# A change to a kernel

A Trainium2 kernel in Tile for eight cores. Each change is traced through the code before it is run; then its result is given, and at the end why.

## The inputs

From the reference program:

~~~python
kernel_name = 'mk_prb_d1_jaxref_r4_564115'
~~~

The reference program's inputs, by name, type and shape, before any split over the cores:

~~~text
L0_attn_x: bfloat16 [8, 1024, 256]
L0_attn_Wq: bfloat16 [256, 256]
L0_attn_bq: bfloat16 [256]
L0_attn_Wk: bfloat16 [256, 256]
L0_attn_bk: bfloat16 [256]
L0_attn_Wv: bfloat16 [256, 256]
L0_attn_bv: bfloat16 [256]
L0_attn_Wo: bfloat16 [256, 256]
L0_attn_bo: bfloat16 [256]
L0_attn_g1: bfloat16 [256]
L0_attn_b1: bfloat16 [256]
L0_attn_W1: bfloat16 [256, 1024]
L0_attn_c1: bfloat16 [1024]
L0_attn_W2: bfloat16 [1024, 256]
L0_attn_c2: bfloat16 [256]
L0_attn_g2: bfloat16 [256]
L0_attn_b2: bfloat16 [256]
L0_ffn_gate_w: bfloat16 [8, 256]
L0_ffn_expert_w: bfloat16 [8, 256, 256]
~~~

## The kernel

This version passes the check below.

~~~python
import ml_dtypes
import numpy as np
from concourse import bass, mybir
from concourse.libnrt import (
    PhysicalAddress,
    get_dma_mask_from_physical,
    logical_to_physical_core_id,
)
BF = mybir.dt.bfloat16
F32 = mybir.dt.float32
I32 = mybir.dt.int32
U32 = mybir.dt.uint32
ALU = mybir.AluOpType
ACTF = mybir.ActivationFunctionType
AX = mybir.AxisListType
S, D, H, HD, FFN, E, NT = 1024, 256, 16, 16, 1024, 8, 8
WIN = 160
PAD = 64
EPS = 1e-5
RANGE = 60
PRO = (64, 0)
def input_shard_spec():
    return {"L0_attn_x": (("core_a", "core_b", "hbm"), None, None)}
def _tables(nc):
    p = np.arange(128)[:, None]
    c = np.arange(32)[None, :]
    first = np.zeros((128, 128), np.float32)
    first[0] = 1.0
    tab = np.concatenate(
        [
            np.eye(128),
            c >= p % 32,
            c <= p % 32,
            first,
            np.broadcast_to(E - np.arange(E), (128, E)),
            (p % 64) // 16 == np.arange(4)[None, :],
            p < np.arange(128)[None, :],
            np.ones((128, 128)),
            np.broadcast_to(128 * np.arange(8), (128, 8)),
            np.broadcast_to(128 * np.tril(np.ones((8, 8)), -1).reshape(-1), (128, 64)),
            np.broadcast_to(np.arange(16), (128, 16)),
        ],
        axis=1,
    )
    return nc.inline_tensor(tab.astype(ml_dtypes.bfloat16), name="tab")
def _band(nc):
    d = np.arange(640)[None, :] - 256 - np.arange(128)[:, None]
    return nc.inline_tensor(np.where(np.abs(d) <= 64, 0.0, -1e30).astype(ml_dtypes.bfloat16), name="band")
def kernel(tc, ins, outs):
    nc = tc.nc
    out = outs[0]
    x = ins["L0_attn_x"]
    V, A, P, PE, SP = nc.vector, nc.scalar, nc.gpsimd, nc.tensor, nc.sync
    from contextlib import ExitStack
    es = ExitStack()
    with es:
        cp = es.enter_context(tc.sbuf_pool(name="const", bufs=1))
        wk = es.enter_context(tc.sbuf_pool(name="work", bufs=3))
        ps_s = es.enter_context(tc.psum_pool(name="ps_s", bufs=2))
        ps_m = es.enter_context(tc.psum_pool(name="ps_m", bufs=2))
        ps_av = es.enter_context(tc.psum_pool(name="ps_av", bufs=2))
        ET = mybir.EngineType
        es_ms = ExitStack()
        es_ms.enter_context(tc.manual_schedule(engines={ET.Pool, ET.SP, ET.PE}))
        def ct(shape, dt, name):
            return cp.tile(shape, dt, name=name)
        def zero(eng, ap):
            eng.memset(ap.bitcast(F32), 0.0)
        xt = ct([128, NT, D], BF, "xt")
        xv = x[:, :, :].rearrange("o (t p) d -> p (o t) d", p=128)
        tab = ct([128, 676], BF, "tabb")
        A.dma_start(out=tab[:], in_=_tables(nc)[:, :])
        for c in range(4):
            SP.dma_start(out=xt[:, 2 * c : 2 * c + 2, :], in_=xv[:, 2 * c : 2 * c + 2, :])
        def load_w(name, kt, n, eng):
            t = ct([128, kt, n], BF, name)
            eng.dma_start(out=t[:], in_=ins[name][:, :].rearrange("(k p) n -> p k n", p=128))
            return t
        ident = tab[:, 0:128]
        tri = tab[:, 128:192].rearrange("p (a c) -> p a c", a=2)
        firstrow = tab[:, 192:320]
        etab = tab[:, 320:328]
        upper = tab[:, 332:460]
        ones = tab[:, 460:588]
        thr = tab[:, 588:596]
        below = tab[:, 596:660].rearrange("p (e f) -> p e f", f=E)
        slot = tab[:, 660:676]
        Wk = load_w("L0_attn_Wk", 2, D, A)
        Wq = load_w("L0_attn_Wq", 2, D, A)
        Wv = load_w("L0_attn_Wv", 2, D, SP)
        def load_pp(name, k):
            t = ct([128, k], BF, name + "_b")
            SP.dma_start(out=t[:], in_=ins[name][:].rearrange("(k p) -> p k", p=128))
            return t
        def load_bc(name):
            t = ct([128, D], BF, name + "_r")
            SP.dma_start(out=t[:], in_=ins[name][:].partition_broadcast(128))
            return t
        def load_row(name):
            t = ct([1, D], BF, name + "_r")
            SP.dma_start(out=t[:], in_=ins[name][:].unsqueeze(0))
            return t
        bqb = load_pp("L0_attn_bq", 2)
        Wo = load_w("L0_attn_Wo", 2, D, SP)
        bvb = load_pp("L0_attn_bv", 2)
        bo = load_row("L0_attn_bo")
        gw = ct([E, D], BF, "gw")
        SP.dma_start(out=gw[:], in_=ins["L0_ffn_gate_w"][:, :])
        ew = ct([128, E, 2, D], BF, "ew")
        ewv = ins["L0_ffn_expert_w"][:, :, :].rearrange("e (f p) h -> p e f h", p=128)
        for c in range(2):
            SP.dma_start(out=ew[:, 4 * c : 4 * c + 4], in_=ewv[:, 4 * c : 4 * c + 4])
        W1 = load_w("L0_attn_W1", 2, FFN, SP)
        b1b = load_pp("L0_attn_b1", 2)
        g1b = load_pp("L0_attn_g1", 2)
        c1b = load_pp("L0_attn_c1", 8)
        c2 = load_row("L0_attn_c2")
        b1r = load_row("L0_attn_b1")
        b2 = load_bc("L0_attn_b2")
        g2 = load_bc("L0_attn_g2")
        W2 = load_w("L0_attn_W2", 8, D, SP)
        kx = ct([128, 2, 2, 16, 4, 32], BF, "kx")
        vs = ct([128, 4, NT, 4, 17], BF, "vs")
        vbdf = [ct([128, 4352], BF, f"vbd{hf}") for hf in range(2)]
        vbd = [v[:].rearrange("p (i s t g d) -> p i s t g d", i=4, s=4, t=4, g=4) for v in vbdf]
        qT = ct([128, 2, S + 2 * PAD], BF, "qT")
        nhalf = ct([128, 8], F32, "nhalf")
        epst = ct([128, 1], F32, "epst")
        sel = ct([128, 4], F32, "sel")
        bq = ct([128, 2], F32, "bq")
        g1 = ct([128, 2], F32, "g1")
        c1 = ct([128, 8], F32, "c1")
        xn = ct([128, NT, D], BF, "xn")
        xnT = ct([128, 2, S], BF, "xnT")
        es_at = ExitStack()
        atp = es_at.enter_context(tc.sbuf_pool(name="attn", bufs=1))
        NPT = 4
        PT = [atp.tile([128, 2, 4, 576], BF, name=f"PT{i}") for i in range(NPT)]
        wz = ct([128, 512], BF, "wz")
        zero(V, wz[:])
        P.memset(epst[:], EPS)
        P.memset(nhalf[:], -0.5)
        dummy = ct([128, 4], F32, "dummy")
        A.activation(dummy[:, 0:1], epst[:], ACTF.Sqrt)
        zero(P, qT[:, :, 0:PAD])
        zero(P, qT[:, :, PAD + S :])
        zero(P, vbdf[0][:])
        P.memset(vs[:, :, :, :, 16:17], 1.0)
        P.tensor_copy(sel[:], tab[:, 328:332])
        zero(P, vbdf[1][:])
        P.tensor_copy(bq[:], bqb[:])
        for t in PT:
            zero(P, t[:, 0, :, 0:64])
            zero(P, t[:, 0, :, 224:352])
            zero(P, t[:, 1, :, 160:288])
            zero(P, t[:, 1, :, 448:512])
        P.tensor_copy(g1[:], g1b[:])
        P.tensor_copy(c1[:], c1b[:])
        cb1 = ct([128, D], BF, "cb1")
        zero(P, cb1[:])
        P.tensor_tensor(out=cb1[0:1, :], in0=c2[:], in1=b1r[:], op=ALU.add)
        NJ = 15
        xs = nc.dram_tensor("xs", [NJ * 128, D], BF)
        ys = nc.dram_tensor("ys", [NJ * 128, D], BF)
        SP.dma_start(out=xs[:, :].rearrange("(j p) d -> p j d", p=128),
                     in_=wz[:, 0:D].unsqueeze(1).to_broadcast([128, NJ, D]))
        wps = ps_av.tile([128, 512], F32, name="av")
        for n in range(26):
            PE.matmul(wps[:], lhsT=wz[:, 0:128], rhs=wz[:], start=True, stop=True)
        mv0 = [wk.tile([128, 2, 2], F32, name=f"mv0{c}") for c in range(4)]
        sds = {}
        def ln0_stats(c):
            for j in range(2):
                st = wk.tile([128, 6], F32, name="st0")
                V.bn_stats(out=st[:], in_=xt[:, 2 * c + j, :])
                V.bn_aggr(out=mv0[c][:, j, :], in_=st[:])
            sds[c] = wk.tile([128, 2], F32, name="sd")
            A.activation(sds[c][:], mv0[c][:, :, 1], ACTF.Sqrt, bias=epst[:])
            if c == 3:
                A.activation(dummy[:, 2:4], sds[c][:], ACTF.Exp, scale=-1.0)
        def ln0_apply(c):
            V.reciprocal(out=mv0[c][:, :, 1], in_=sds[c][:])
            tp = ps_m.tile([128, 2, 256], BF, name="mm")
            for j in range(2):
                t = 2 * c + j
                V.tensor_scalar(
                    out=xn[:, t, :], in0=xt[:, t, :], scalar1=mv0[c][:, j, 0:1], scalar2=mv0[c][:, j, 1:2],
                    op0=ALU.subtract, op1=ALU.mult,
                )
                for k in range(2):
                    PE.transpose(
                        tp[:, k, 128 * j : 128 * j + 128],
                        xn[:, t, 128 * k : 128 * k + 128], ident,
                    )
            A.copy(xnT[:, :, 256 * c : 256 * c + 256], tp[:])
        def proj(hf, pts=(0, 1)):
            cs = slice(512 * hf, 512 * hf + 512)
            for pt in pts:
                pk = ps_s.tile([128, 2, 512], F32, name="s")
                for w, W in enumerate((Wk, Wq)):
                    for k in range(2):
                        PE.matmul(pk[:, w], lhsT=W[:, k, 128 * pt : 128 * pt + 128],
                                  rhs=xnT[:, k, cs], start=k == 0, stop=k == 1)
                kT = wk.tile([128, 16, 32], BF, name="kT")
                A.copy(kT[:].rearrange("p b j -> p (b j)"), pk[:, 0])
                for i in range(4):
                    V.tensor_scalar_mul(kx[:, hf, pt, :, i, :], kT[:], sel[:, i : i + 1])
                qo = qT[:, pt, PAD + 512 * hf : PAD + 512 * hf + 512]
                A.activation(qo, pk[:, 1], ACTF.Identity, bias=bq[:, pt : pt + 1])
        def vproj(t):
            pv = ps_av.tile([128, 4, 4, 16], F32, name="av")
            for k in range(2):
                PE.matmul(pv[:], lhsT=xnT[:, k, 128 * t : 128 * t + 128],
                          rhs=Wv[:, k, :].rearrange("p (g i d) -> p i g d", g=4, i=4),
                          start=k == 0, stop=k == 1)
            if t % 2:
                A.copy(vs[:, :, t, :, 0:16], pv[:])
            else:
                V.tensor_copy(vs[:, :, t, :, 0:16], pv[:])
        vdram = [nc.dram_tensor(f"vdram{hf}", [128, 1088], BF) for hf in range(2)]
        def vspread(hf):
            ts = slice(4 * hf, 4 * hf + 4)
            SP.dma_start(out=vdram[hf].rearrange("p (i t n) -> p i t n", i=4, t=4),
                         in_=vs[:, :, ts].rearrange("p i t g d -> p i t (g d)"))
            for i in range(4):
                SP.dma_start(
                    out=vbd[hf][32 * i : 32 * i + 32, i].rearrange("j s t g d -> j s (t g d)"),
                    in_=vdram[hf].rearrange("(s j) (i n) -> j i s n", s=4, i=4)[:, i])
        gT = ct([128, 2, E], BF, "gT")
        oh = ct([128, NT + 1, E], BF, "oh")
        P.memset(oh[:, NT, :], 0.0)
        posi = ct([128, NT], U32, "posi")
        tei = ct([1, 16], I32, "tei")
        xsb = ct([128, NJ, D], BF, "xsb")
        def gate_transpose():
            gp = ps_m.tile([128, 2, E], BF, name="mm")
            for k in range(2):
                PE.transpose(gp[:, k, :], gw[:, 128 * k : 128 * k + 128], ident[0:E, 0:E])
            A.copy(gT[:], gp[:])
        def gate_scores():
            sc = ps_m.tile([128, NT, E], F32, name="mm")
            for t in range(NT):
                for k in range(2):
                    PE.matmul(sc[:, t, :], lhsT=xnT[:, k, 128 * t : 128 * t + 128], rhs=gT[:, k, :],
                              start=k == 0, stop=k == 1)
            scs = wk.tile([128, NT, E], F32, name="scs")
            V.tensor_copy(scs[:], sc[:])
            mx = wk.tile([128, NT], F32, name="mx")
            V.tensor_reduce(out=mx[:], in_=scs[:], axis=AX.X, op=ALU.max)
            eq = wk.tile([128, NT, E], F32, name="eq")
            eb = etab.unsqueeze(1).to_broadcast([128, NT, E])
            V.tensor_tensor(out=eq[:], in0=scs[:], in1=mx[:].unsqueeze(2).to_broadcast([128, NT, E]), op=ALU.is_ge)
            V.tensor_tensor(out=eq[:], in0=eq[:], in1=eb, op=ALU.mult)
            code = wk.tile([128, NT], F32, name="code")
            V.tensor_reduce(out=code[:], in_=eq[:], axis=AX.X, op=ALU.max)
            V.tensor_tensor(out=oh[:, 0:NT, :], in0=code[:].unsqueeze(2).to_broadcast([128, NT, E]), in1=eb, op=ALU.is_equal)
        def gate_sort():
            rk = ps_m.tile([128, NT + 1, E], F32, name="mm")
            PE.matmul(rk[:], lhsT=upper, rhs=oh[:], start=True, stop=False)
            for t in range(NT):
                PE.matmul(rk[:, t + 1 :, :], lhsT=ones, rhs=oh[:, t : t + 1, :].to_broadcast([128, NT - t, E]),
                          start=False, stop=t == NT - 1)
            rks = wk.tile([128, NT + 1, E], F32, name="rks")
            V.tensor_copy(rks[:], rk[:])
            w = wk.tile([128, 16, E], F32, name="gw0")
            tl = wk.tile([128, E], F32, name="tl")
            V.tensor_tensor(out=w[:, 0:E, :], in0=rks[:, NT, :].unsqueeze(2).to_broadcast([128, E, 8]),
                            in1=thr.unsqueeze(1).to_broadcast([128, E, 8]), op=ALU.is_gt)
            V.tensor_reduce(out=tl[:], in_=w[:, 0:E, :], axis=AX.X, op=ALU.add)
            bs = wk.tile([128, E], F32, name="bs")
            V.tensor_tensor(out=w[:, 0:E, :], in0=below, in1=tl[:].unsqueeze(1).to_broadcast([128, E, E]), op=ALU.mult)
            V.tensor_reduce(out=bs[:], in_=w[:, 0:E, :], axis=AX.X, op=ALU.add)
            po = wk.tile([128, NT, E], F32, name="po")
            V.tensor_tensor(out=po[:], in0=rks[:, 0:NT, :], in1=bs[:].unsqueeze(1).to_broadcast([128, NT, E]), op=ALU.add)
            V.tensor_tensor(out=po[:], in0=po[:], in1=oh[:, 0:NT, :], op=ALU.mult)
            pos = wk.tile([128, NT], F32, name="pos")
            V.tensor_reduce(out=pos[:], in_=po[:], axis=AX.X, op=ALU.add)
            V.tensor_copy(posi[:], pos[:])
            sent = []
            for t in range(NT):
                d = P.indirect_dma_start(
                    out=xs[:, :], out_offset=bass.IndirectOffsetOnAxis(ap=posi[:, t : t + 1], axis=0),
                    in_=xn[:, t, :], in_offset=None)
                for o in sent:
                    tc.declare_no_dep(d.ins, o.ins, reason="distinct rows")
                sent.append(d)
            en = wk.tile([1, E], F32, name="en")
            V.tensor_single_scalar(en[:], bs[0:1, :], 1.0 / 128.0, op=ALU.mult)
            V.tensor_tensor(out=en[:], in0=en[:], in1=tl[0:1, :], op=ALU.add)
            V.tensor_tensor(out=w[0:1], in0=slot[0:1, :].unsqueeze(2).to_broadcast([1, 16, E]),
                            in1=en[:].unsqueeze(1).to_broadcast([1, 16, E]), op=ALU.is_ge)
            te = wk.tile([1, 16], F32, name="te")
            V.tensor_reduce(out=te[:], in_=w[0:1], axis=AX.X, op=ALU.add)
            V.tensor_single_scalar(te[:], te[:], float(E - 1), op=ALU.min)
            V.tensor_copy(tei[:], te[:])
        def load_sorted():
            for h in range(2):
                js = slice(8 * h, min(8 * h + 8, NJ))
                SP.dma_start(out=xsb[:, js, :], in_=xs[:, :].rearrange("(j p) d -> p j d", p=128)[:, js])
        weT = ct([128, E, 2, D], BF, "weT")
        xnb = ct([128, NT, D], BF, "xnb")
        base = ct([128, NT, D], BF, "base")
        c1f = ct([128, 8], F32, "c1f")
        W1g = ct([128, 2, FFN], BF, "W1g")
        dg1 = ct([128, 2, 128], BF, "dg1")
        def fold_wo():
            ro = wk.tile([128, D], BF, name="ro")
            rp = ps_m.tile([128, D], F32, name="mm")
            for k in range(2):
                PE.matmul(rp[:], lhsT=bvb[:, k : k + 1].to_broadcast([128, 128]), rhs=Wo[:, k, :],
                          start=k == 0, stop=False)
            PE.matmul(rp[:], lhsT=firstrow[0:1, :], rhs=bo[:], start=False, stop=True)
            A.copy(ro[:], rp[:])
            V.tensor_tensor(out=xnb[:], in0=xn[:], in1=ro[:].unsqueeze(1).to_broadcast([128, NT, D]), op=ALU.add)
        def fold_w1():
            c1p = ps_m.tile([128, 8], F32, name="mm")
            for f in range(8):
                for k in range(2):
                    PE.matmul(c1p[:, f : f + 1], lhsT=W1[:, k, 128 * f : 128 * f + 128], rhs=b1b[:, k : k + 1],
                              start=k == 0, stop=k == 1)
            V.tensor_tensor(out=c1f[:], in0=c1p[:], in1=c1[:], op=ALU.add)
            for k in range(2):
                V.tensor_scalar_mul(W1g[:, k, :], W1[:, k, :], g1[:, k : k + 1])
                V.tensor_scalar_mul(dg1[:, k, :], ident, g1[:, k : k + 1])
        def we_transpose(e):
            tp = ps_m.tile([128, 2, D], BF, name="mm")
            for k in range(2):
                for f in range(2):
                    PE.transpose(tp[:, k, 128 * f : 128 * f + 128], ew[:, e, f, 128 * k : 128 * k + 128], ident)
            if e % 2:
                A.copy(weT[:, e], tp[:])
            else:
                V.tensor_copy(weT[:, e], tp[:])
        def base_part(c):
            ts = slice(2 * c, 2 * c + 2)
            P.tensor_tensor(out=base[:, ts], in0=xn[:, ts], in1=xt[:, ts], op=ALU.add)
        n1T = ct([128, 2, S], BF, "n1T")
        rec = ct([128, NT, H], F32, "rec")
        obs, ots, us, mvs = {}, {}, {}, {}
        def pwin(tb, pr):
            return PT[tb % NPT][:, pr].rearrange("p g (k c) -> p g k c", c=288)[:, :, :, PRO[pr] : PRO[pr] + WIN]
        def scores(tb, pr, pt):
            v = pwin(tb, pr)
            sp = ps_s.tile([128, 2, 512], F32, name="s")
            for kk in range(2):
                kb = 4 * tb + 2 * pr + kk
                w0 = 32 * kb
                for rr in range(2):
                    PE.matmul(
                        sp[:, rr, WIN * kk : WIN * kk + WIN],
                        lhsT=kx[64 * rr : 64 * rr + 64, kb // 16, pt, kb % 16].rearrange("p i j -> p (i j)"),
                        rhs=qT[64 * rr : 64 * rr + 64, pt, w0 : w0 + WIN],
                        start=True, stop=True,
                    )
            A.activation(v[:, 2 * pt : 2 * pt + 2],
                         sp[:, :, 0 : 2 * WIN].rearrange("p r (k c) -> p r k c", c=WIN),
                         ACTF.Exp, scale=0.25)
        def mask(tb, pr):
            v = pwin(tb, pr)
            for a in range(2):
                (P if a and tb > 3 else V).tensor_tensor(
                    out=v[:, :, :, 128 * a : 128 * a + 32], in0=v[:, :, :, 128 * a : 128 * a + 32],
                    in1=tri[:, a, :].unsqueeze(1).unsqueeze(1).to_broadcast([128, 4, 2, 32]), op=ALU.mult)
        def attend(t, g, av):
            kbs = list(range(max(0, 4 * t - 2), min(31, 4 * t + 5) + 1))
            for n, kb in enumerate(kbs):
                tb, kk = kb // 4, kb % 4
                half = t - (tb - 1 if kk < 2 else tb)
                c0 = 256 * (kk % 2) + 128 * half
                PE.matmul(av[:, g], lhsT=PT[tb % NPT][:, kk // 2, g, c0 : c0 + 128],
                          rhs=vbd[kb // 16][:, :, kb % 4, kb // 4 % 4, g, :], start=n == 0, stop=n == len(kbs) - 1)
        def norm(t, av):
            avv = av[:].rearrange("p g i d -> p (g i) d")
            V.reciprocal(out=rec[:, t, :].unsqueeze(2), in_=avv[:, :, 16:17])
            obs[t] = wk.tile([128, H, HD], BF, name="ob")
            V.tensor_tensor(out=obs[t][:], in0=avv[:, :, 0:16],
                            in1=rec[:, t, :].unsqueeze(2).to_broadcast([128, H, HD]), op=ALU.mult)
        def o_transpose(t):
            tp = ps_m.tile([128, 2, 128], BF, name="mm")
            ob = obs[t][:].rearrange("p h d -> p (h d)")
            for k in range(2):
                PE.transpose(tp[:, k, :], ob[:, 128 * k : 128 * k + 128], ident)
            ots[t] = wk.tile([128, 2, 128], BF, name="OT")
            if t < 5:
                A.copy(ots[t][:], tp[:])
            else:
                V.tensor_copy(ots[t][:], tp[:])
        def o_proj(t):
            pa = ps_m.tile([128, D], F32, name="mm")
            for k in range(2):
                PE.matmul(pa[:], lhsT=ots[t][:, k, :], rhs=Wo[:, k, :], start=k == 0, stop=k == 1)
            us[t] = wk.tile([128, D], F32, name="u")
            V.tensor_tensor(out=us[t][:], in0=pa[:], in1=xnb[:, t, :], op=ALU.add)
            st = wk.tile([128, 6], F32, name="st1")
            mvs[t] = wk.tile([128, 2], F32, name="mv1")
            V.bn_stats(out=st[:], in_=us[t][:])
            V.bn_aggr(out=mvs[t][:], in_=st[:])
            V.tensor_scalar_add(mvs[t][:, 1:2], mvs[t][:, 1:2], EPS)
            P.tensor_tensor(out=mvs[t][:, 1:2], in0=mvs[t][:, 1:2], in1=nhalf[:, 0:1], op=ALU.pow)
        n1s = {}
        def ln1(t):
            n1s[t] = wk.tile([128, D], BF, name="n1")
            V.tensor_scalar(out=n1s[t][:], in0=us[t][:], scalar1=mvs[t][:, 0:1], scalar2=mvs[t][:, 1:2],
                            op0=ALU.subtract, op1=ALU.mult)
        def n1_transpose(t):
            th = ps_m.tile([128, 2, 128], BF, name="mm")
            for k in range(2):
                PE.transpose(th[:, k, :], n1s[t][:, 128 * k : 128 * k + 128], ident)
            if t < 4:
                A.copy(n1T[:, :, 128 * t : 128 * t + 128], th[:])
            else:
                V.tensor_copy(n1T[:, :, 128 * t : 128 * t + 128], th[:])
        ysb = ct([128, NJ, D], BF, "ysb")
        xsTs = {}
        regs = []
        def load_experts():
            _, vals = nc.values_load_multi_w_load_instructions(
                tei[0:1, 0:NJ], engines=[mybir.EngineType.PE], min_val=0, max_val=E - 1,
                skip_runtime_bounds_check_because="clamped to E - 1 above, and a sum of 0/1 flags is not negative")
            regs.extend(vals)
        def job_transpose(p):
            n = min(2, NJ - 2 * p)
            tp = ps_m.tile([128, 2, 2, 128], BF, name="mm")
            for q in range(n):
                for k in range(2):
                    PE.transpose(tp[:, q, k, :], xsb[:, 2 * p + q, 128 * k : 128 * k + 128], ident)
            xsTs[p] = wk.tile([128, 2, 2, 128], BF, name="xsT")
            A.copy(xsTs[p][:, 0:n], tp[:, 0:n])
        def job_matmul(p):
            n = min(2, NJ - 2 * p)
            pm = ps_m.tile([128, 2, D], F32, name="mm")
            for q in range(n):
                for k in range(2):
                    PE.matmul(pm[:, q], lhsT=xsTs[p][:, q, k, :], rhs=weT[:, bass.ds(regs[2 * p + q], 1), k, :],
                              start=k == 0, stop=k == 1)
            V.tensor_tensor(out=ysb[:, 2 * p : 2 * p + n, :], in0=pm[:, 0:n],
                            in1=b2[:].unsqueeze(1).to_broadcast([128, n, D]), op=ALU.add)
            if p in (3, 7):
                js = slice(8 * (p // 4), 2 * p + n)
                SP.dma_start(out=ys[:, :].rearrange("(j p) d -> p j d", p=128)[:, js], in_=ysb[:, js])
        def expert_gather(t):
            P.indirect_dma_start(
                out=base[:, t, :], out_offset=None,
                in_=ys[:, :], in_offset=bass.IndirectOffsetOnAxis(ap=posi[:, t : t + 1], axis=0),
                compute_op=ALU.add)
        ln0_stats(0)
        ln0_stats(1)
        ln0_apply(0)
        ln0_stats(2)
        ln0_apply(1)
        ln0_stats(3)
        ln0_apply(2)
        ln0_apply(3)
        for c in range(4):
            base_part(c)
        gate_transpose()
        for t in range(4):
            vproj(t)
        vspread(0)
        proj(0)
        gate_scores()
        vproj(4)
        scores(0, 0, 0)
        vproj(5)
        vproj(6)
        scores(0, 0, 1)
        mask(0, 0)
        vproj(7)
        vspread(1)
        scores(0, 1, 0)
        gate_sort()
        load_sorted()
        scores(0, 1, 1)
        mask(0, 1)
        proj(1, [0])
        scores(1, 0, 0)
        fold_wo()
        scores(1, 0, 1)
        mask(1, 0)
        proj(1, [1])
        scores(1, 1, 0)
        we_transpose(0)
        scores(1, 1, 1)
        mask(1, 1)
        jobs = list(range(8))
        pend = []
        def job_step():
            if jobs:
                j = jobs.pop(0)
                job_transpose(j)
                pend.append(j)
            if len(pend) > 1 or (pend and not jobs):
                job_matmul(pend.pop(0))
        okc = ct([128, NT], F32, "okc")
        flag = ct([1, 1], I32, "flag")
        def guard_tile(t):
            lo = wk.tile([128, H], F32, name="lo")
            V.tensor_single_scalar(lo[:], rec[:, t, :], 2.0**-RANGE, op=ALU.is_ge)
            V.scalar_tensor_tensor(out=lo[:], in0=rec[:, t, :], scalar=2.0**RANGE, in1=lo[:],
                                   op0=ALU.is_le, op1=ALU.mult)
            V.tensor_reduce(out=okc[:, t : t + 1], in_=lo[:], axis=AX.X, op=ALU.add)
        def guard_flag():
            okb = wk.tile([128, NT], BF, name="okb")
            V.tensor_copy(okb[:], okc[:])
            cnt = ps_m.tile([1, NT], F32, name="mm")
            PE.matmul(cnt[:], lhsT=ones[:, 0:1], rhs=okb[:], start=True, stop=True)
            cs = wk.tile([1, 1], F32, name="cs")
            V.tensor_reduce(out=cs[:], in_=cnt[:], axis=AX.X, op=ALU.add)
            V.tensor_copy(flag[:], cs[:])
        band = _band(nc)
        GT = ct([128, 4, 8, 256], BF, "GT")
        def ffn1(c, f2s=range(4)):
            for f2 in f2s:
                pf = ps_s.tile([128, 2, 512], F32, name="s")
                for w in range(2):
                    f = 2 * f2 + w
                    for k in range(2):
                        PE.matmul(pf[:, w, 0:256], lhsT=W1g[:, k, 128 * f : 128 * f + 128],
                                  rhs=n1T[:, k, 256 * c : 256 * c + 256], start=k == 0, stop=k == 1)
                for w in range(2):
                    f = 2 * f2 + w
                    A.activation(GT[:, c, f, :], pf[:, w, 0:256], ACTF.Gelu_apprx_tanh, bias=c1f[:, f : f + 1])
        def safe_attention(chunks):
            with tc.sbuf_pool(name="safe", bufs=1) as sf:
                ef = ew[:].rearrange("p e f h -> p (e f h)")
                bc = ef[:, 0:768].bitcast(F32)
                u = ef[:, 768:1280].bitcast(F32)
                kc = ef[:, 1280:1664].rearrange("p (c b j) -> p c b j", c=3, b=4)
                qc = ef[:, 1664:1792]
                ob = ef[:, 1792:2048].rearrange("p (g i d) -> p g i d", g=4, i=4)
                oT = ef[:, 2048:2304].rearrange("p (k q) -> p k q", k=2)
                n1 = ef[:, 2304:2560]
                n1c = ef[:, 2560:3072].rearrange("p (k q) -> p k q", k=2)
                w1c = ef[:, 3072:3328].rearrange("p (k q) -> p k q", k=2)
                xf = xsb[:].rearrange("p j d -> p (j d)")
                sc = xf[:, 0:1536].bitcast(F32).rearrange("p (r n) -> p r n", r=2)
                pb = xf[:, 1536:2304].rearrange("p (r n) -> p r n", r=2)
                pT = xf[:, 2304:3072].rearrange("p (r n) -> p r n", r=2)
                bias = xf[:, 3072:3712]
                A.dma_start(out=bias, in_=band[:, :])
                vc = sf.tile([128, 3, 2, 17], BF, name="vc")
                mx = sf.tile([128, 2], F32, name="smx")
                rc = sf.tile([128, 2], F32, name="rc")
                st = sf.tile([128, 6], F32, name="sst")
                mv = sf.tile([128, 2], F32, name="smv")
                def bound(v, hi):
                    return v.with_bounds(min_val=0, max_val=hi)
                with tc.For_i(0, NT, 1) as t:
                    T0 = bound(t - ((t + 7) >> 3) - ((t + 1) >> 3), NT - 3)
                    V.tensor_copy(bc, bias[:, bass.ds(bound((T0 - t) * 128 + 256, 256), 384)])
                    with tc.For_i(0, 8, 1) as n:
                        pt, i = bound(n >> 2, 1), bound(n % 4, 3)
                        V.tensor_copy(qc, qT[:, bass.ds(pt, 1), bass.ds(t * 128 + PAD, 128)]
                                      .rearrange("p o q -> p (o q)"))
                        for c in range(3):
                            Tc = T0 + c
                            V.tensor_copy(kc[:, c], kx[:, bass.ds(bound(Tc >> 2, 1), 1), bass.ds(pt, 1),
                                                       bass.ds(bound((Tc % 4) * 4, 12), 4), bass.ds(i, 1), :]
                                          .rearrange("p a b k i j -> p (a b k) (i j)"))
                        V.tensor_copy(vc[:], vs[:, bass.ds(i, 1), bass.ds(T0, 3), bass.ds(bound(pt * 2, 2), 2), :]
                                      .rearrange("p o t g d -> p (o t) g d"))
                        sp = ps_s.tile([128, 2, 512], F32, name="s")
                        for rr in range(2):
                            rows = slice(64 * rr, 64 * rr + 64)
                            PE.matmul(sp[:, rr, 0:384], lhsT=qc[rows], rhs=kc[rows], start=True, stop=True)
                        V.scalar_tensor_tensor(out=sc, in0=sp[:, :, 0:384], scalar=0.25,
                                               in1=bc.unsqueeze(1).to_broadcast([128, 2, 384]),
                                               op0=ALU.mult, op1=ALU.add)
                        V.tensor_reduce(out=mx[:], in_=sc, axis=AX.X, op=ALU.max)
                        V.tensor_tensor(out=sc, in0=sc,
                                        in1=mx[:].unsqueeze(2).to_broadcast([128, 2, 384]), op=ALU.subtract)
                        A.activation(pb, sc, ACTF.Exp)
                        tp = ps_m.tile([128, 2, 384], BF, name="mm")
                        for rr in range(2):
                            for c in range(3):
                                cs = slice(128 * c, 128 * c + 128)
                                PE.transpose(tp[:, rr, cs], pb[:, rr, cs], ident)
                        V.tensor_copy(pT, tp[:])
                        av = ps_s.tile([128, 2, 17], F32, name="s")
                        for rr in range(2):
                            for c in range(3):
                                PE.matmul(av[:, rr], lhsT=pT[:, rr, 128 * c : 128 * c + 128],
                                          rhs=vc[:, c, rr, :], start=c == 0, stop=c == 2)
                        V.reciprocal(out=rc[:].unsqueeze(2), in_=av[:, :, 16:17])
                        V.tensor_tensor(out=ob[:, bass.ds(bound(pt * 2, 2), 2), bass.ds(i, 1), :]
                                        .rearrange("p g o d -> p g (o d)"), in0=av[:, :, 0:16],
                                        in1=rc[:].unsqueeze(2).to_broadcast([128, 2, HD]), op=ALU.mult)
                    tp = ps_m.tile([128, 2, 128], BF, name="mm")
                    obf = ob.rearrange("p g i d -> p (g i d)")
                    for k in range(2):
                        PE.transpose(tp[:, k, :], obf[:, 128 * k : 128 * k + 128], ident)
                    V.tensor_copy(oT, tp[:])
                    pa = ps_m.tile([128, D], F32, name="mm")
                    for k in range(2):
                        PE.matmul(pa[:], lhsT=oT[:, k, :], rhs=Wo[:, k, :], start=k == 0, stop=k == 1)
                    V.tensor_tensor(out=u, in0=pa[:], in1=xnb[:, bass.ds(t, 1), :].rearrange("p o d -> p (o d)"), op=ALU.add)
                    V.bn_stats(out=st[:], in_=u)
                    V.bn_aggr(out=mv[:], in_=st[:])
                    V.tensor_scalar_add(mv[:, 1:2], mv[:, 1:2], EPS)
                    P.tensor_tensor(out=mv[:, 1:2], in0=mv[:, 1:2], in1=nhalf[:, 0:1], op=ALU.pow)
                    V.tensor_scalar(out=n1, in0=u, scalar1=mv[:, 0:1], scalar2=mv[:, 1:2],
                                    op0=ALU.subtract, op1=ALU.mult)
                    th = ps_m.tile([128, 2, 128], BF, name="mm")
                    for k in range(2):
                        PE.transpose(th[:, k, :], n1[:, 128 * k : 128 * k + 128], ident)
                    V.tensor_copy(n1T[:, :, bass.ds(t * 128, 128)], th[:])
                if chunks:
                    b1c = sf.tile([128, 1], F32, name="b1c")
                    with tc.For_i(0, 8 * chunks, 1) as n:
                        c, f = bound(n >> 3, chunks - 1), bound(n % 8, 7)
                        V.tensor_copy(n1c, n1T[:, :, bass.ds(bound(c * 256, 256 * chunks - 256), 256)])
                        V.tensor_copy(w1c, W1g[:, :, bass.ds(bound(f * 128, 896), 128)])
                        V.tensor_copy(b1c[:], c1f[:, bass.ds(f, 1)])
                        pf = ps_m.tile([128, 256], F32, name="mm")
                        for k in range(2):
                            PE.matmul(pf[:], lhsT=w1c[:, k, :], rhs=n1c[:, k], start=k == 0, stop=k == 1)
                        A.activation(GT[:, bass.ds(c, 1), bass.ds(f, 1), :].rearrange("p a b n -> p (a b n)"), pf[:],
                                     ACTF.Gelu_apprx_tanh, bias=b1c[:])
        fin = ct([128, NT, D], BF, "fin")
        parts = [[t] for t in range(NT)]
        mv2, cgs, negs, sts = {}, {}, {}, {}
        p2s = {}
        def ffn2_mm(c):
            for t in parts[c]:
                if c in (0, 1, 4, 5):
                    p2 = ps_av.tile([128, D], F32, name="av")
                elif c in (2, 3, 7):
                    p2 = ps_m.tile([128, D], F32, name="mm")
                else:
                    p2 = ps_s.tile([128, D], F32, name="s")
                p2s[t] = p2
                PE.matmul(p2[:], lhsT=firstrow, rhs=cb1[:], start=True, stop=False)
                for k in range(2):
                    PE.matmul(p2[:, 128 * k : 128 * k + 128], lhsT=n1T[:, k, 128 * t : 128 * t + 128],
                              rhs=dg1[:, k, :], start=False, stop=False)
                for f in range(8):
                    PE.matmul(p2[:], lhsT=GT[:, t // 2, f, 128 * (t % 2) : 128 * (t % 2) + 128], rhs=W2[:, f, :],
                              start=False, stop=f == 7)
        def ffn2_redo(tiles):
            with tc.sbuf_pool(name="redo", bufs=1) as sf:
                ef = ew[:].rearrange("p e f h -> p (e f h)")
                gc, wc = ef[:, 3328:3584], ef[:, 3584:3840]
                for t in tiles:
                    PE.matmul(p2s[t][:], lhsT=firstrow, rhs=cb1[:], start=True, stop=False)
                    for k in range(2):
                        PE.matmul(p2s[t][:, 128 * k : 128 * k + 128], lhsT=n1T[:, k, 128 * t : 128 * t + 128],
                                  rhs=dg1[:, k, :], start=False, stop=False)
                with tc.For_i(0, 8, 1) as n:
                    f = n.with_bounds(min_val=0, max_val=7)
                    V.tensor_copy(gc, GT[:, 0, bass.ds(f, 1), :].rearrange("p b n -> p (b n)"))
                    V.tensor_copy(wc, W2[:, bass.ds(f, 1), :].rearrange("p b n -> p (b n)"))
                    for t in tiles:
                        PE.matmul(p2s[t][:], lhsT=gc[:, 128 * t : 128 * t + 128], rhs=wc, start=False, stop=True)
        on_act = (5,)
        def ffn2_bn(t):
            sts[t] = wk.tile([128, 6], F32, name="st2")
            V.bn_stats(out=sts[t][:], in_=p2s[t][:])
        def ffn2_aggr(t):
            mv2[t] = mv = wk.tile([128, 2], F32, name="mv2")
            V.bn_aggr(out=mv[:], in_=sts[t][:])
            V.tensor_scalar_add(mv[:, 1:2], mv[:, 1:2], EPS)
            P.tensor_tensor(out=mv[:, 1:2], in0=mv[:, 1:2], in1=nhalf[:, 0:1], op=ALU.pow)
            if t in on_act:
                negs[t] = wk.tile([128, 2], F32, name="nm")
                V.tensor_single_scalar(negs[t][:, 0:1], mv[:, 0:1], -1.0, op=ALU.mult)
                A.activation(negs[t][:, 1:2], negs[t][:, 0:1], ACTF.Identity, scale=mv[:, 1:2])
                cgs[t] = wk.tile([128, D], BF, name="cg")
                A.activation(cgs[t][:], p2s[t][:], ACTF.Identity, scale=mv[:, 1:2], bias=negs[t][:, 1:2])
        def ffn2_cg(t):
            cgs[t] = wk.tile([128, D], BF, name="cg")
            V.scalar_tensor_tensor(out=cgs[t][:], in0=p2s[t][:], scalar=mv2[t][:, 0:1], in1=g2[:],
                                   op0=ALU.subtract, op1=ALU.mult)
        def ffn2_fin(t):
            if t in on_act:
                V.tensor_tensor(out=cgs[t][:], in0=cgs[t][:], in1=g2[:], op=ALU.mult)
                V.tensor_tensor(out=fin[:, t, :], in0=cgs[t][:], in1=base[:, t, :], op=ALU.add)
            else:
                V.scalar_tensor_tensor(out=fin[:, t, :], in0=cgs[t][:], scalar=mv2[t][:, 1:2], in1=base[:, t, :],
                                       op0=ALU.mult, op1=ALU.add)
            SP.dma_start(out=out[0].rearrange("(t p) d -> p t d", p=128)[:, t : t + 1], in_=fin[:, t : t + 1])
        def gather(cc, c):
            tiles = parts[c]
            ts = slice(tiles[0], tiles[-1] + 1)
            for arm in tc.SwitchCoreId([mybir.EngineType.Pool, mybir.EngineType.SP], n=256):
                node = arm.logical // 128
                r = arm.logical % 8
                lead = arm.logical % 128 - r
                dst = logical_to_physical_core_id(lead, node, trn_type="TRN2")
                if r == 0:
                    total = 0
                    for q in range(1, 8):
                        src = logical_to_physical_core_id(lead + q, node, trn_type="TRN2")
                        total += bin(get_dma_mask_from_physical(src, dst)).count("1")
                    cc.wait_inc(cc.sems[c], total, acquire=[recv[:, :, ts]])
                    for t in tiles:
                        SP.dma_start(
                            out=out[1:8].rearrange("q (t p) d -> p t q d", p=128)[:, t],
                            in_=recv[:, 1:8, t])
                else:
                    pa = PhysicalAddress.from_phys(dst)
                    mask = get_dma_mask_from_physical(arm.pa.phys, dst)
                    cc.remote_dma(
                        recv[:, r, ts], fin[:, ts],
                        remote_sem=cc.sems[c], pid=pa.pnc, routing_id=pa.rid, dma_engine_mask=mask)
        fill = []
        def filler(n=1):
            for _ in range(n):
                if fill:
                    fill.pop(0)()
        def step(t):
            if t < NT:
                av = ps_av.tile([128, 4, 4, 17], F32, name="av")
            if t == 3:
                load_experts()
            if 2 <= t:
                ln1(t - 2)
            for q in range(4):
                if t + 2 < NT:
                    scores(t + 2, q // 2, q % 2)
                    if q % 2:
                        mask(t + 2, q // 2)
                if t < NT:
                    attend(t, q, av)
                if q == 1 and 1 <= t <= NT:
                    o_transpose(t - 1)
                if q == 2 and 1 <= t <= NT:
                    o_proj(t - 1)
                filler()
                if q == 2:
                    for g in {6: (0, 1, 2), 7: (3, 4)}.get(t, ()):
                        expert_gather(g)
            if 2 <= t:
                n1_transpose(t - 2)
            if t < NT:
                norm(t, av)
                guard_tile(t)
        def ffn1_part(c, f2):
            return lambda: ffn1(c, [f2])
        for t in range(6):
            if t == 0:
                fill += [lambda e=e: we_transpose(e) for e in range(1, 8)] + [fold_w1]
            if t == 3:
                fill += [job_step] * 9
            step(t)
        assert not fill, len(fill)
        fill += [ffn1_part(c, f2) for c in range(2) for f2 in range(4)]
        step(6)
        step(7)
        es_at.close()
        recv = es.enter_context(tc.sbuf_pool(name="late", bufs=1)).tile([128, 8, NT, D], BF, name="recv")
        with tc.collective(replica_groups=[list(range(8))], shared_outs=[recv[:]], sems=len(parts)) as cc:
            cc.wait_entry_barrier(synchronizes=[recv[:]])
            fill += [ffn1_part(2, f2) for f2 in range(4)]
            filler()
            expert_gather(5)
            o_transpose(7)
            ln1(6)
            filler()
            o_proj(7)
            expert_gather(6)
            expert_gather(7)
            n1_transpose(6)
            filler()
            guard_flag()
            filler()
            ln1(7)
            ffn2_mm(0)
            ffn2_mm(1)
            n1_transpose(7)
            good = nc.values_load(flag[0:1, 0:1], min_val=0, max_val=S * H,
                                  skip_runtime_bounds_check_because="a sum of S * H flags that are 0 or 1")
            with tc.If(good < S * H):
                safe_attention(3)
                ffn2_redo([0, 1])
            es_ms.close()
            with tc.manual_schedule(engines={ET.Pool, ET.SP, ET.PE, ET.Activation, ET.DVE}):
                ffn1(3, [0, 1])
                ffn2_mm(2)
                ffn2_mm(3)
                ffn1(3, [2, 3])
                for t in range(4, NT):
                    ffn2_mm(t)
                for op in (
                    "b0 a0 c0 b1 f0 a1 g0 c1 b2 f1 a2 g1 c2 b3 f2 a3 g2 c3 f3 g3 b4 a4 c4 b5 f4 a5 g4 "
                    "b6 a6 c6 f5 g5 f6 g6 b7 a7 c7 f7 g7"
                ).split():
                    do = {"b": ffn2_bn, "a": ffn2_aggr, "c": ffn2_cg, "f": ffn2_fin,
                          "g": lambda t: gather(cc, t)}[op[0]]
                    do(int(op[1]))
~~~

## The check

Each version is built for the chip and then run in the instruction-level simulator with its race detector on. The run must end, and the outputs must be finite and agree with the reference within bounds. A version can fail by a data race, a semaphore race, a deadlock, NaN or inf, wrong values, a read of memory that it has not written, or a refusal by the build. The simulator fills memory that was never written with NaN and refuses most reads of bytes that still belong to an earlier tile. Tile gives a tile its slot at its first write; tiles of one tag take their slots in the order in which the code first writes them, while other ready work may be reordered; a deadlock over slots is found when the kernel is built.

## Change 1, to the kernel above

~~~diff
--- before.py
+++ after.py
@@ -57,8 +57,8 @@
         cp = es.enter_context(tc.sbuf_pool(name="const", bufs=1))
         wk = es.enter_context(tc.sbuf_pool(name="work", bufs=3))
         ps_s = es.enter_context(tc.psum_pool(name="ps_s", bufs=2))
-        ps_m = es.enter_context(tc.psum_pool(name="ps_m", bufs=2))
-        ps_av = es.enter_context(tc.psum_pool(name="ps_av", bufs=2))
+        ps_m = es.enter_context(tc.psum_pool(name="ps_m", bufs=3))
+        ps_av = es.enter_context(tc.psum_pool(name="ps_av", bufs=1))
         ET = mybir.EngineType
         es_ms = ExitStack()
         es_ms.enter_context(tc.manual_schedule(engines={ET.Pool, ET.SP, ET.PE}))
@@ -489,7 +489,7 @@
                 j = jobs.pop(0)
                 job_transpose(j)
                 pend.append(j)
-            if len(pend) > 1 or (pend and not jobs):
+            if len(pend) > 2 or (pend and not jobs):
                 job_matmul(pend.pop(0))
         okc = ct([128, NT], F32, "okc")
         flag = ct([1, 1], I32, "flag")
@@ -590,7 +590,7 @@
                     for k in range(2):
                         PE.transpose(tp[:, k, :], obf[:, 128 * k : 128 * k + 128], ident)
                     V.tensor_copy(oT, tp[:])
-                    pa = ps_m.tile([128, D], F32, name="mm")
+                    pa = ps_s.tile([128, D], F32, name="s")
                     for k in range(2):
                         PE.matmul(pa[:], lhsT=oT[:, k, :], rhs=Wo[:, k, :], start=k == 0, stop=k == 1)
                     V.tensor_tensor(out=u, in0=pa[:], in1=xnb[:, bass.ds(t, 1), :].rearrange("p o d -> p (o d)"), op=ALU.add)
@@ -600,7 +600,7 @@
                     P.tensor_tensor(out=mv[:, 1:2], in0=mv[:, 1:2], in1=nhalf[:, 0:1], op=ALU.pow)
                     V.tensor_scalar(out=n1, in0=u, scalar1=mv[:, 0:1], scalar2=mv[:, 1:2],
                                     op0=ALU.subtract, op1=ALU.mult)
-                    th = ps_m.tile([128, 2, 128], BF, name="mm")
+                    th = ps_s.tile([128, 2, 128], BF, name="s")
                     for k in range(2):
                         PE.transpose(th[:, k, :], n1[:, 128 * k : 128 * k + 128], ident)
                     V.tensor_copy(n1T[:, :, bass.ds(t * 128, 128)], th[:])
@@ -622,9 +622,9 @@
         p2s = {}
         def ffn2_mm(c):
             for t in parts[c]:
-                if c in (0, 1, 4, 5):
+                if c in (0, 5):
                     p2 = ps_av.tile([128, D], F32, name="av")
-                elif c in (2, 3, 7):
+                elif c in (1, 2, 3, 4, 7):
                     p2 = ps_m.tile([128, D], F32, name="mm")
                 else:
                     p2 = ps_s.tile([128, D], F32, name="s")
@@ -740,7 +740,7 @@
             if t == 0:
                 fill += [lambda e=e: we_transpose(e) for e in range(1, 8)] + [fold_w1]
             if t == 3:
-                fill += [job_step] * 9
+                fill += [job_step] * 10
             step(t)
         assert not fill, len(fill)
         fill += [ffn1_part(c, f2) for c in range(2) for f2 in range(4)]
~~~

### Trace

1. The diff, hunk by hunk.
   - Pools: `ps_m` goes from 2 to 3 slots and `ps_av` from 2 to 1 (tags "mm" and "av").
   - `job_step`: the matmul threshold becomes `len(pend) > 2`. It touches tag "xsT" in `wk` and the order of the `ysb`/`ys` writes.
   - `safe_attention`: `pa` and, in the next hunk, `th` move from tag "mm" to tag "s".
   - `ffn2_mm`: "av" now serves c = 0 and 5, "mm" serves 1, 2, 3, 4 and 7, and "s" still serves 6.
   - Main loop: `[job_step] * 10` replaces 9.

2. PSUM space. An "s" tile is `[128, 2, 512]` F32 = 4096 bytes, two banks, times 2 slots = 4 banks. The largest "mm" tile is `[128, 2, D]` F32 = 2048 bytes, one bank, times 3 = 3. An "av" tile is at most 2048 bytes (`wps`), times 1 = 1. The sum is 4 + 3 + 1 = 8 banks, and the Trainium skill's PSUM page gives 8 of 2 KiB per partition. The 4 + 2 + 2 of the old version is the same total, so it fits.

3. Job counts. Call 1 leaves pend [0], call 2 leaves [0,1], and call 3 reaches [0,1,2] and runs matmul 0. Call 4 runs matmul 1. Call 8 appends 7, finds [5,6,7] and runs matmul 5. Call 9 has no jobs and runs 6; call 10 runs 7. Ten calls are needed and ten are queued. Steps 3, 4 and 5 pop up to four each, so the tenth pop comes in step 5 at q = 1, and `assert not fill` holds.

4. Does "xsT" overflow its 3 slots? At call 3, xsT 0, 1 and 2 are live; matmul 0 then reads xsT 0. At call 4 the `A.copy` into xsT 3 needs that slot, whose last reader stands earlier on PE. At call 8, xsT 7 takes the slot of xsT 4, read by matmul 4 in call 7. The most ever live is three, which fits exactly.

5. Does the later matmul 7 miss a consumer? `if p in (3, 7)` stores `ys` blocks j = 0..7 (128 rows each) at call 6 and 8..14 at call 10, in step 5. The first `expert_gather` is at step 6, q = 2, traced after both, so its read of `ys` depends on both stores. `regs` are loaded at the start of step 3, before matmul 0. No read moves ahead of its writer.

6. Does a single "av" slot block the early code? `wps` has only PE writers and is finished with after them. Each `vproj(t)` then waits for the copy of the previous `pv` into `vs`. That copy needs only `pv` and the constant tile `vs`, never a later PE instruction. This costs time but makes no cycle.

7. The same question for `step`. `attend(t + 1)` must wait for `norm(t)`, which reads `av` into `rec` and `obs[t]`. The "ob" slot of `norm(t)` belonged to `obs[t-3]`, last read by `o_transpose(t-3)` in step t-2, earlier on PE. For t = 3, that is `o_transpose(0)` in step 1. For t = 7 it is `o_transpose(4)` in step 5. So `norm(t)` depends on nothing after `attend(t + 1)`. With one slot PE stalls, but the waits point backward.

8. The tail before the `If`. "mm" tiles come in order: `o_transpose(7)`, `o_proj(7)`, `n1_transpose(6)`, `cnt`, `p2s[1]`, `n1_transpose(7)`. All but `p2s[1]` are read by V and freed. `p2s[0]` takes the "av" slot after `norm(7)`. Both p2 tiles stay live through the `If`, because `ffn2_redo([0, 1])` writes them and `b0`/`b1` read them later.

9. Can `safe_attention` starve on "mm" with one slot pinned? Three slots minus `p2s[1]` leaves two. The remaining users are the inner `tp`, outer `tp` and `pf`. Each is drained by a V or A op before the next is needed: inner `tp` by `V.tensor_copy(pT, ...)`, outer `tp` by `V.tensor_copy(oT, ...)`, `pf` by the Gelu. A strict ring by allocation count would hand outer `tp` the slot of `p2s[1]` and close a cycle with reads after the `If`. However, the allocator takes a slot from a free pool, so a pinned slot is passed over. Two free slots then suffice.

10. The moved `pa` and `th`. At this point no p2 tile holds "s": `ffn2_mm(6)` is traced after the `If`, and the `ffn1` tiles are drained by their activations. In a trip the "s" order is `sp`, `av`, `pa`, `th`. `sp` is read into `sc`, `av` into `rc` and `ob`, `pa` into `u`, `th` into `n1T`. Each finishes with V, so two slots rotate. The shapes are 1024 bytes F32 and 512 bytes BF in a 4096-byte slot, within the first bank. The transpose output is BF like its input, and V may read PSUM.

11. After the `If`: "mm" holds `p2s[1]`, `p2s[2]`, `p2s[3]`. `ffn2_mm(4)` waits for a release. The DVE order "b0 a0 c0 b1 f0 a1 g0 c1" reaches c1 needing only tiles 0 and 1, then frees `p2s[1]`. `ffn2_mm(5)` takes "av" after c0. `ffn2_mm(6)` takes "s" after `ffn1(3, [2, 3])` is drained. `ffn2_mm(7)` takes "mm" after c2, which needs only tile 2. On DVE, b4 comes after c3, by which time PE has what it needs.

12. Does a wait across `g0` make trouble, since c1 follows the core switch? The switch names only Pool and SP, and `gather(cc, 0)` needs `fin` tile 0, not tile 4. The a1 `pow` on Pool stands before g0. DVE reaches c1 without PE's tile 4, so no loop forms. Tile 5's ACT reads come after both `ffn1(3)` parts in ACT's order.

13. PSUM bits. `ffn2_mm(1)` and its redo open with `start=True` over a bank of their own. The skill's PSUM page says such a matmul clears the written bits of the whole bank on its quadrants. Each "mm" slot is a bank, so no other open group is cleared.

14. Weighing. Counts, banks and live ranges close. The riskiest access is the outer `tp` in `safe_attention` while `p2s[1]` is held across the branch; `V.tensor_copy(pT, tp[:])` frees the slot it can use. A slot deadlock there is the remaining doubt. The forecast is that the version passes.

Verdict before the run: it passes the check (chance of passing: 80 in 100).

### Result

The version passed the check.

## Why change 1 passed

A near version deadlocked:

~~~text
concourse.bass_interp.DeadlockException: Deadlock detected!
Tile mm_1629 (needed by I-1592, BassTileLoopBlock from kernel.py::548) is waiting for a slot of tag 'mm' (without tag= or offset=, a tile's tag is its name) of pool 'ps_m' (bufs=3); only 1 of that tag's slots is held (by mm_1559), but this control-flow block can't start until as many are free as its body uses.
If the tiles on a line above must be live at the same time, raise bufs= for their tag or give some of them another tag.
Core 0, ins I-1664, BassTileLoopBlock from kernel.py::609 deadlocked waiting for instruction I-1662, InstTensorCopy from kernel.py::606 to complete in instruction I-1664
[cut]
~~~

From that version to this one:

~~~diff
--- before.py
+++ after.py
@@ -490,5 +490,5 @@
                 job_transpose(j)
                 pend.append(j)
-            if len(pend) > 1 or (pend and not jobs):
+            if len(pend) > 2 or (pend and not jobs):
                 job_matmul(pend.pop(0))
         okc = ct([128, NT], F32, "okc")
@@ -591,5 +591,5 @@
                         PE.transpose(tp[:, k, :], obf[:, 128 * k : 128 * k + 128], ident)
                     V.tensor_copy(oT, tp[:])
-                    pa = ps_m.tile([128, D], F32, name="mm")
+                    pa = ps_s.tile([128, D], F32, name="s")
                     for k in range(2):
                         PE.matmul(pa[:], lhsT=oT[:, k, :], rhs=Wo[:, k, :], start=k == 0, stop=k == 1)
@@ -601,5 +601,5 @@
                     V.tensor_scalar(out=n1, in0=u, scalar1=mv[:, 0:1], scalar2=mv[:, 1:2],
                                     op0=ALU.subtract, op1=ALU.mult)
-                    th = ps_m.tile([128, 2, 128], BF, name="mm")
+                    th = ps_s.tile([128, 2, 128], BF, name="s")
                     for k in range(2):
                         PE.transpose(th[:, k, :], n1[:, 128 * k : 128 * k + 128], ident)
@@ -741,5 +741,5 @@
                 fill += [lambda e=e: we_transpose(e) for e in range(1, 8)] + [fold_w1]
             if t == 3:
-                fill += [job_step] * 9
+                fill += [job_step] * 10
             step(t)
         assert not fill, len(fill)
~~~

The riskiest place is the outer `tc.For_i(0, NT, 1)` loop of `safe_attention`. `ffn2_mm(1)` now puts `p2s[1]` in a "mm" slot, and that tile lives across the `tc.If`, because `ffn2_redo([0, 1])` writes it and `b1` reads it afterwards. Two of the three "mm" slots remain.

The message states the deciding rule: a control-flow block can't start "until as many are free as its body uses". It is not enough that each tile is drained before the next one needs a slot.

In the near version the loop body has four "mm" tiles: the inner `tp`, the outer `tp`, `pa` and `th`, more than the two free slots. The build reported one slot held, by mm_1559 (in the code only `p2s[1]` is a "mm" tile written before the `If` and read after it), and the loop waiting for another; with `bufs=3` the holder is released only after the block, so it deadlocked.

Here `pa = ps_s.tile([128, D], F32, name="s")` and `th = ps_s.tile([128, 2, 128], BF, name="s")` leave two "mm" tiles in the body, which two free slots cover; `pf`, the third "mm" tile under the `If`, is in a second loop. The body's four "s" tiles take turns in the two "s" slots, and both are free then: the tail's `ffn1` tiles are drained and `ffn2_mm(6)` comes after the `If`.

In the kernel before the change, `p2s[0]` and `p2s[1]` were both "av" tiles, so no "mm" tile stayed live across the loop. No run that moves only one of `pa` and `th` is shown; the two `job_step` hunks touch no tile of the loop.

On a chip. No chip run of this version is shown, and a pass in the simulator leaves that open.

The trace in hindsight. The forecast was right. Step 9 decided it: it found `p2s[1]` held across the `If`, left two "mm" slots and counted the remaining users as the inner `tp`, the outer `tp` and `pf`. Step 9's ground was draining and a guess at the allocator, "takes a slot from a free pool". It lacks the block rule, and its drain argument would also have cleared the near version, where `pa` and `th` drain into V too. The pass settles the slot doubt left in step 14, and with it the count of ten job calls and the late `ffn2_mm` slots.

To carry over. When a change leaves a tile of a tag live across a Tile loop, and the loop's body uses no tile of that tag that is already live, count the slots of that tag that the loop's body uses (one for each of its tiles, at most `bufs`) and compare with the slots free at its start; showing that each is drained in turn is not enough.
